# A change to a kernel

A Trainium2 kernel in raw Bass. Each change is traced through the code before it is run; then its result is given, and at the end why.

## The inputs

From the reference program:

~~~python
kernel_name = 'mk_adaln_d2_jaxref_r8_2ca892'
~~~

The reference program's inputs, by name, type and shape:

~~~text
L0_attn_x: float32 [2, 2048, 128]
L0_attn_Wq: float32 [128, 128]
L0_attn_Wk: float32 [128, 128]
L0_attn_Wv: float32 [128, 128]
L0_attn_Wo: float32 [128, 128]
L0_attn_alpha_raw: float32 [1, 16, 1, 1]
L0_attn_beta_raw: float32 [1, 16, 1, 1]
L0_ffn_Wqkv: float32 [6, 128, 3072]
L0_ffn_q_scale: float32 [6, 64]
L0_ffn_k_scale: float32 [6, 64]
L0_ffn_Wo: float32 [6, 1024, 128]
L0_ffn_ln_g: float32 [6, 128]
L0_ffn_ln_b: float32 [6, 128]
L0_ffn_W1: float32 [6, 128, 682]
L0_ffn_b1: float32 [6, 682]
L0_ffn_W2: float32 [6, 341, 128]
L0_ffn_b2: float32 [6, 128]
L0_c: float32 [2, 128]
L0_wmod: float32 [128, 768]
L1_attn_ln1_w: float32 [128]
L1_attn_ln1_b: float32 [128]
L1_attn_q_w: float32 [64, 128]
L1_attn_q_b: float32 [64]
L1_attn_k_w: float32 [64, 128]
L1_attn_k_b: float32 [64]
L1_attn_v_w: float32 [128, 128]
L1_attn_v_b: float32 [128]
L1_attn_o_w: float32 [128, 128]
L1_attn_o_b: float32 [128]
L1_attn_ln2_w: float32 [128]
L1_attn_ln2_b: float32 [128]
L1_attn_f1_w: float32 [512, 128]
L1_attn_f1_b: float32 [512]
L1_attn_f2_w: float32 [128, 512]
L1_attn_f2_b: float32 [128]
L1_ffn_wqkv: float32 [2, 128, 1536]
L1_ffn_q_scale: float32 [2, 64]
L1_ffn_k_scale: float32 [2, 64]
L1_ffn_wo: float32 [2, 512, 128]
L1_ffn_ln_g: float32 [2, 128]
L1_ffn_ln_b: float32 [2, 128]
L1_ffn_w1: float32 [2, 128, 682]
L1_ffn_b1: float32 [2, 682]
L1_ffn_w2: float32 [2, 341, 128]
L1_ffn_b2: float32 [2, 128]
L1_c: float32 [2, 128]
L1_wmod: float32 [128, 768]
~~~

## The kernel

This version passes the check below. Parts that the changes do not touch are left out, as marked.

~~~python
from contextlib import ExitStack, contextmanager
from dataclasses import dataclass
import numpy as np
import concourse.bass as bass
from concourse import mybir
from concourse.bass import ds
F32, BF16, I32 = mybir.dt.float32, mybir.dt.bfloat16, mybir.dt.int32
ACT = mybir.ActivationFunctionType
ALU = mybir.AluOpType
AX = mybir.AxisListType
LN_EPS = 1e-5
TILES = 32
ROWS = 2 * 2049
class Steps:
    def __init__(self, eng, sem):
        self.eng, self.sem, self.base, self.n = eng, sem, 0, 0
    def __call__(self, ins, settle=True):
        self.n += 1
        ins.then_inc(self.sem, 1)
        if settle:
            self.eng.wait_ge(self.sem, self.base + self.n)
        return self.base + self.n
    def settle(self):
        self.eng.wait_ge(self.sem, self.base + self.n)
    def turn(self, before, i, per):
        self.base, self.n = before + i * per, 0
@contextmanager
def stage_semaphores(nc, prefix):
    taken = []
    def take(name):
        taken.append(nc.alloc_semaphore(name=f"{prefix}_{name}"))
        return taken[-1]
    yield take
    nc.clear_and_free_semaphores(taken)
    nc.all_engine_barrier()
def wait(eng, sem, value):
    if not isinstance(value, int) or value > 0:
        eng.wait_ge(sem, value)
# ... lines 39 to 44 left out
def inverse_root(step, nc, out, x, half, tmp, newtons=3):
    step(nc.vector.tensor_scalar(out.bitcast(I32), x.bitcast(I32), -0.5, 1597463007.0, ALU.mult, ALU.add))
    step(nc.vector.tensor_scalar(half, x, -0.5, None, ALU.mult))
    for _ in range(newtons):
        step(nc.vector.tensor_tensor(tmp, out, out, ALU.mult))
        step(nc.vector.tensor_tensor(tmp, tmp, half, ALU.mult))
        step(nc.vector.scalar_tensor_tensor(out, tmp, 1.5, out, ALU.add, ALU.mult))
def group_stats(nc, dve, step, x, mean, rstd, bufs):
    st, mv, var, half, tmp = bufs
    for g in range(8):
# ... lines 55 to 59 left out
        step(nc.vector.tensor_scalar(var[:, 4 * g:4 * g + 4], mv[:, :, 1], LN_EPS, None, ALU.add))
    inverse_root(step, nc, rstd[:, :], var[:, :], half[:, :], tmp[:, :])
def modulated_group(nc, step, x, mean, rstd, out, mods, g, layer, part, done):
    for j in range(4):
        T = 4 * g + j
        step(nc.vector.tensor_scalar(out[:, j, :], x[:, T, :], mean[:, T:T + 1], rstd[:, T:T + 1], ALU.subtract, ALU.mult), settle=(j == 3))
    k = g // 4 + 2 * layer
# ... lines 67 to 124 stand in the diff
        keep = lambda n, shape, dt=F32: ctx.enter_context(nc.sbuf_tensor(f"da_{n}", shape, dt))
        mem = keep("mem", [128, 64, 128])
        ident = keep("ident", [128, 128])
        block01 = keep("block01", [128, 16])
        trans_a = keep("trans_a", [128, DH, N_SUB])
# ... lines 130 to 136 stand in the diff
            h = sb("h", [128, 2, 4, 128])
            w3 = sb("w3", [128, 384])
            qs = sb("qs", [128, SUB, 128])
            ks = sb("ks", [128, SUB, 128])
            vs = sb("vs", [128, SUB, H, DH + 1])
            state = sb("state", [128, 2, DH, 128])
# ... lines 143 to 148 stand in the diff
            ones_set = sem("ones_set")
            state_init, factors = sem("state_init"), sem("factors")
            multiplied, summed, outer, updated = ([sem(f"{n}_{part}") for part in ("decay", "write")] for n in ("multiplied", "summed", "outer", "updated"))
            k_forget = hT[:, :].rearrange("p (t d) -> p t d", t=SUB)
            def over_rows(k):
                return k.rearrange("p (h e o) -> p e h o", e=DH, o=1).to_broadcast([128, DH, H, DH])
            def blocks(a):
                return a.rearrange("p e (h r) -> p e h r", r=DH)
# ... lines 157 to 170 stand in the diff
                    sp.wait_ge(ones_set, 1)
                    sp.dma_start(qkv_dram[2].rearrange("(s t) d -> s t d", t=SUB), vs[:, :, :, :].rearrange("s t h e -> s t (h e)")).then_inc(stored, 16)
                    sp.wait_ge(stored, 32)
                    sp.wait_ge(k_normed, 1)
                    sp.dma_start(qkv_dram[1].rearrange("(s t) d -> s t d", t=SUB), ks[:, :, :]).then_inc(stored, 16)
# ... lines 176 to 182 stand in the diff
                        for i in range(4):
                            last = nc.tensor.transpose(ps[g % 2][:, 128 * i:128 * i + 128], h[:, g % 2, i, :], ident[:, :])
                        last.then_inc(hT_ps, 1)
                    pe.wait_ge(hT_done, 8)
                    for t in range(SUB):
                        wait(pe, q_out, t - 3)
                        wait(pe, v_out, t - 3)
                        nc.tensor.matmul(ps[2 + t % 4][:, 0:384], hT[:, t:4096:SUB], w3[:, :], start=True, stop=True).then_inc(proj_ps, 1)
                    for t in range(SUB):
                        for part in range(2):
                            pe.wait_ge(multiplied[part], t + 1)
                            for e in range(DH):
                                last = nc.tensor.matmul(ps[2 + part][:, 0:128], ident[:, :], prod[:, part, e, :], start=(e == 0), stop=(part == 0 and e == DH - 1))
                            if part == 1:
                                last = nc.tensor.matmul(ps[3][:, 0:128].rearrange("p (h d) -> p h d", d=DH), ident[:, :], vs[:, t, :, 0:DH], start=False, stop=True)
                            last.then_inc(summed[part], 1)
                    pe.wait_ge(state_done, 1)
                    pe.wait_ge(v_out, SUB)
                    for j in range(4):
                        wait(pe, tr_done, 2 * (j - 1))
                        for i in range(4):
                            n = 4 * j + i
                            last = nc.tensor.transpose(ps[j % 2][:, 128 * i:128 * i + 128], (state[:, 0, n, :] if n < DH else prod[:, 1, n - DH, :]), ident[:, :])
# ... lines 206 to 212 stand in the diff
                        act.wait_ge(hT_ps, g + 1)
                        nc.scalar.activation(hT[:, 512 * g:512 * g + 512], ps[g % 2][:, :], ACT.Copy).then_inc(hT_done, 1)
                    for t in range(SUB):
                        act.wait_ge(proj_ps, t + 1)
                        nc.scalar.activation(qs[:, t, :], ps[2 + t % 4][:, 0:128], ACT.Copy).then_inc(q_out, 1)
                        nc.scalar.activation(ks[:, t, :], ps[2 + t % 4][:, 128:256], ACT.Copy).then_inc(k_out, 1)
                        nc.scalar.activation(vs[:, t, :, 0:DH], ps[2 + t % 4][:, 256:384].rearrange("p (h e) -> p h e", e=DH), ACT.Copy).then_inc(v_out, 1)
                    for j in range(4):
                        act.wait_ge(tr_ps, j + 1)
                        dst = (trans_a if j < 2 else trans_b)[:, 4 * (j % 2):4 * (j % 2) + 4, :]
                        nc.scalar.activation(dst, ps[j % 2][:, :].rearrange("p (i s) -> p i s", i=4), ACT.Copy).then_inc(tr_done, 2)
                @block.gpsimd
                def _(pool):
                    nc.gpsimd.memset(vs[:, :, :, DH:DH + 1], 1.0).then_inc(ones_set, 1)
# ... lines 227 to 234 stand in the diff
                    dve.wait_ge(sig_exp, 2)
                    for v, f in ((alpha, -0.5), (beta, 2.0)):
# ... lines 237 to 246 stand in the diff
                    step(nc.vector.tensor_scalar(rk_x[:, :], rk_x[:, :], 1e-24, None, ALU.max))
                    inverse_root(step, nc, rk[:, :], rk_x[:, :], rk_half[:, :], rk_tmp[:, :])
                    kg = kf.rearrange("p (g e) -> p g e", e=DH)
                    rkg = rk[:, :].rearrange("p (g o) -> p g o", o=1).to_broadcast([128, SUB * H, DH])
                    nc.vector.tensor_tensor(kg, kg, rkg, ALU.mult).then_inc(k_normed, 1)
                    dve.wait_ge(k_normed, 1)
                    dve.wait_ge(v_out, SUB)
                    dve.wait_ge(stored, 32)
                    vb = vs[:, :, :, 0:DH]
                    per_head = lambda a: a[:, :].rearrange("p (o h u) -> p o h u", o=1, u=1).to_broadcast([128, SUB, H, DH])
                    nc.vector.tensor_tensor(vb, vb, per_head(beta), ALU.mult).then_inc(factors, 1)
                    nc.vector.tensor_tensor(k_forget.rearrange("p t (h e) -> p t h e", e=DH), ks[:, :, :].rearrange("p t (h e) -> p t h e", e=DH), per_head(alpha), ALU.mult).then_inc(factors, 1)
                    step(nc.vector.memset(state[:, :, :, :], 0.0))
                    for e in range(DH):
                        nc.vector.memset(blocks(state[:, 0, :, :])[:, e, :, e], 1.0).then_inc(state_init, 1)
                    dve.wait_ge(state_init, DH)
                    dve.wait_ge(factors, 2)
                    def multiply(part, t):
                        wait(dve, updated[part], t)
                        nc.vector.tensor_tensor(blocks(prod[:, part, :, :]), blocks(state[:, part, :, :]), over_rows(k_forget[:, t, :]), ALU.mult).then_inc(multiplied[part], 1)
                    def update(part, t):
                        dve.wait_ge(summed[part], t + 1)
                        u = ps[2 + part][:, 0:128].rearrange("p (o h r) -> p o h r", o=1, r=DH).to_broadcast([128, DH, H, DH])
                        nc.vector.tensor_tensor(blocks(prod[:, part, :, :]), u, over_rows(ks[:, t, :]), ALU.mult).then_inc(outer[part], 1)
                        dve.wait_ge(outer[part], t + 1)
                        nc.vector.tensor_tensor(state[:, part, :, :], state[:, part, :, :], prod[:, part, :, :], ALU.add).then_inc(updated[part], 1)
                    multiply(0, 0)
                    for t in range(SUB):
                        multiply(1, t)
                        update(0, t)
                        if t + 1 < SUB:
                            multiply(0, t + 1)
                        update(1, t)
                    for part in range(2):
                        dve.wait_ge(updated[part], SUB)
                    step(nc.vector.tensor_copy(prod[:, 1, :, :].rearrange("p d (h e) -> p e h d", e=DH), blocks(state[:, 1, :, :])))
                    dve.sem_inc(state_done, 1)
        with ExitStack() as c3:
            sb = lambda n, shape, dt=F32: c3.enter_context(nc.sbuf_tensor(f"da_{n}", shape, dt))
            ps = [c3.enter_context(nc.psum_tensor(f"da_psb{i}", [128, 512], F32)) for i in range(4)]
# ... lines 287 to 290 left out
            m_init, a_built, m_ps, m_done, wide, wide_ps, mem_done, seq = (sem("c_" + n) for n in ("m_init", "a_built", "m_ps", "m_done", "wide", "wide_ps", "mem_done", "seq"))
            with nc.Block() as block:
                @block.gpsimd
                def _(pool):
                    def emit(s, par):
                        wait(pool, m_ps, 2 * (s - 1))
                        for b in range(2):
                            src = trans_a[:, :, ds(64 * b + s, 1)].rearrange("p e (o n) -> p (n o) e", o=1).to_broadcast([128, 16, DH])
                            nc.gpsimd.tensor_tensor(a_bd[:, par, b, :].rearrange("p (h e) -> p h e", e=DH), src,
                                                    block01[:, :].rearrange("p (h o) -> p h o", o=1).to_broadcast([128, 16, DH]), ALU.mult).then_inc(a_built, 1)
                    pairs(pool, 64, emit)
                @block.tensor
                def _(pe):
                    pe.wait_ge(m_init, 1)
                    def emit(s, par):
                        for b in range(2):
                            pe.wait_ge(a_built, 2 * s + b + 1)
                            wait(pe, m_done, 2 * (s - 1) + b + 1)
                            nc.tensor.matmul(ps[b][:, 0:DH], a_bd[:, par, b, :], mT[:, b, ds(s, 1), :].rearrange("p o d -> p (o d)"),
                                             start=True, stop=True).then_inc(m_ps, 1)
                    pairs(pe, 64, emit)
                    for n in range(16):
                        pe.wait_ge(wide, n + 1)
                        wait(pe, mem_done, n - 1)
                        for i in range(4):
                            last = nc.tensor.transpose(ps[2 + n % 2][:, 128 * i:128 * i + 128], m_bd[:, n % 2, i, :], ident[:, :])
                        last.then_inc(wide_ps, 1)
                @block.scalar
                def _(act):
                    for n in range(16):
                        act.wait_ge(wide_ps, n + 1)
                        nc.scalar.activation(mem[:, 4 * n:4 * n + 4, :], ps[2 + n % 2][:, :].rearrange("p (i c) -> p i c", i=4), ACT.Copy).then_inc(mem_done, 1)
                @block.vector
                def _(dve):
                    step = Steps(dve, seq)
                    step(nc.vector.tensor_scalar(tenth[:, :], block01[:, :], 0.1, None, ALU.mult))
                    nc.vector.memset(mT[:, :, 0:1, :], 0.0).then_inc(m_init, 1)
                    def emit(s, par):
                        for b in range(2):
                            dve.wait_ge(m_ps, 2 * s + b + 1)
                            nc.vector.tensor_tensor(mT[:, b, ds(s + 1, 1), :].rearrange("p o d -> p (o d)"), ps[b][:, 0:DH],
                                                    trans_b[:, :, ds(64 * b + s, 1)].rearrange("p d n -> p (d n)"), ALU.add).then_inc(m_done, 1)
                    pairs(dve, 64, emit)
                    dve.wait_ge(m_done, 128)
                    dve.wait_ge(m_init, 1)
                    for n in range(16):
                        wait(dve, wide_ps, n - 1)
                        for i in range(4):
                            c = 4 * n + i
                            src = mT[:, c // 32, 2 * (c % 32), :]
                            last = nc.vector.tensor_tensor(m_bd[:, n % 2, i, :].rearrange("p (h d) -> p h d", d=DH),
                                                           src.rearrange("p (o d) -> p o d", o=1).to_broadcast([128, 16, DH]),
                                                           tenth[:, :].rearrange("p (h o) -> p h o", o=1).to_broadcast([128, 16, DH]), ALU.mult)
                        last.then_inc(wide, 1)
        with ExitStack() as c4:
# ... lines 346 to 362 left out
            S = {n: sem("t_" + n) for n in (
# ... lines 364 to 389 left out
            with nc.Block() as block:
                @block.sync
                def _(sp):
                    sp.dma_start(w_o[:, :], w_oT).then_inc(S["const"], 16)
                    sp.dma_start(causal[:, :], tables["causal64"]).then_inc(S["const"], 16)
                    sp.dma_start(ident_bf[:, :], tables["ident_bf"]).then_inc(S["const"], 16)
                    for i in range(-1, TILES + LAST):
                        t = i + 1
                        if live(t):
                            wait(sp, S["padded"], count(t - 2))
                            wait(sp, S["attq_ps"], count(t - 2))
                            sp.dma_start(q_in[:, t % 2, :], qkv_dram[0][t * 128:t * 128 + 128, :]).then_inc(qk_loaded[t % 2], 16)
                            sp.dma_start(k_in[:, t % 2, :], qkv_dram[1][t * 128:t * 128 + 128, :]).then_inc(qk_loaded[t % 2], 16)
                        t = i - 2
                        if live(t):
                            wait(sp, S["o_done"], count(t - 2))
                            for half_ in range(2):
                                sp.dma_start(v_in[64 * half_:64 * half_ + 64, t % 2, :, :],
                                             qkv_dram[2][t * 128:t * 128 + 128, :].rearrange("(c k) d -> k c d", c=2)).then_inc(v_loaded[t % 2], 16)
                @block.gpsimd
                def _(pool):
                    pool.wait_ge(S["zeroed"], 2)
                    for i in range(TILES + 2):
                        t = i
                        if live(t):
                            pool.wait_ge(qk_loaded[t % 2], loads(t, 32))
                            wait(pool, S["kT_ps"], count(t - 2))
                            nc.gpsimd.tensor_copy(q_pad[:, t % 2, :, 0:DH], q_in[:, t % 2, :].rearrange("p (h e) -> p h e", e=DH))
                            nc.gpsimd.tensor_copy(k_pad[:, t % 2, :, 0:DH], k_in[:, t % 2, :].rearrange("p (h e) -> p h e", e=DH)).then_inc(S["padded"], 1)
                        t = i - 2
                        if live(t):
                            wait(pool, S["o_done"], count(t - 2))
                            nc.gpsimd.tensor_copy(mem_t[:, t % 2, :, :], mem[:, 2 * t:2 * t + 2, :]).then_inc(S["mem_ready"], 1)
                @block.tensor
                def _(pe):
# ... lines 425 to 490 left out
                    def prob_transposes(i):
                        t = i - 2
                        if live(t):
                            wait(pe, S["kT_done"], count(i))
                            wait(pe, S["pT_done"], count(t - 1, 2))
                            pe.wait_ge(S["exped"], count(t, 2))
# ... lines 497 to 518 left out
                def _(act):
                    def emit(i):
                        if live(i):
                            act.wait_ge(S["qT_ps"], i + 1)
                            wait(act, S["s_done"], i - 1)
                            nc.scalar.activation(q_T[:, i % 2, :], t_ps[0][:, :], ACT.Copy).then_inc(S["qT_done"], 1)
# ... lines 525 to 528 left out
                        nc.scalar.activation(att_q[:, i % 4, a:b], o_ps[:, 0, 256 + a:256 + b], ACT.Copy).then_inc(S["attq_done"], 1)
                        if live(i):
                            act.wait_ge(S["kT_ps"], i + 1)
                            nc.scalar.activation(k_T[:, i % 2, :], t_ps[1][:, :], ACT.Copy).then_inc(S["kT_done"], 1)
                        t = i - 2
                        if live(t):
                            wait(act, S["o_done"], t)
                            for j in range(2):
                                act.wait_ge(S["pT_ps"], 2 * t + j + 1)
                                nc.scalar.activation(p_T[:, j, :, :], t_ps[j][:, :].rearrange("p (h q) -> p h q", h=4), ACT.Copy).then_inc(S["pT_done"], 1)
                        t = i - 1
                        if live(t):
                            for h in range(2):
                                act.wait_ge(S["shifted"], 2 * t + h + 1)
                                ph = p[:, t % 2, 2 * h:2 * h + 2, :, :]
                                nc.scalar.activation(ph, ph, ACT.Exp, scale=float(DH) ** -0.5).then_inc(S["exped"], 1)
# ... lines 545 to 547 left out
                def _(dve):
                    def normalise(i):
                        t = i - 3
                        if live(t):
                            dve.wait_ge(S["o_done"], t + 1)
                            wait(dve, S["scaled"], t)
                            nc.vector.reciprocal(recip[:, :, :].rearrange("x p (j h) -> x j p h", j=2), O_VIEW[:, :, :, :, 8]).then_inc(S["rec_done"], 1)
# ... lines 555 to 569 left out
                    def shift(i):
                        t = i - 1
                        if live(t):
                            dve.wait_ge(S["s_done"], t + 1)
                            wait(dve, S["pT_ps"], 2 * (t - 2) + 2)
                            for h in range(2):
# ... lines 576 to 579 left out
                                wide = neg_max[:, 2 * h:2 * h + 2, :].rearrange("x h (g o) -> x h g o", o=1).to_broadcast([128, 2, 4, 64])
# ... lines 581 to 590 left out
def feed_stage(nc, name, xr, mods, layer, z, x_rows):
    with ExitStack() as ctx:
        sb = lambda n, shape, dt=F32: ctx.enter_context(nc.sbuf_tensor(f"{name}_{n}", shape, dt))
        sem = ctx.enter_context(stage_semaphores(nc, name))
        st, mv = sb("st", [128, 4, 6]), sb("mv", [128, 4, 2])
        mean, var, rstd, half, tmp = (sb(n, [128, 32]) for n in ("mean", "var", "rstd", "half", "tmp"))
        seq, h_ready = sem("seq"), sem("h_ready")
        stored = [sem("stored0"), sem("stored1")]
        with nc.Block() as block:
            @block.vector
            def _(dve):
                step = Steps(dve, seq)
                group_stats(nc, dve, step, xr, mean, rstd, (st, mv, var, half, tmp))
                for g in range(8):
                    modulated_group(nc, step, xr, mean, rstd, z[:, 4 * g:4 * g + 4, :], mods, g, layer, 1, h_ready)
            @block.sync
            def _(sp):
                for g in range(8):
                    sp.wait_ge(h_ready, g + 1)
                    r = 512 * g + g // 4 + 1
                    sp.dma_start(x_rows[r:r + 512, :].rearrange("(t p) d -> p t d", p=128), z[:, 4 * g:4 * g + 4, :]).then_inc(stored[g % 2], 16)
                for j in range(2):
                    sp.wait_ge(stored[j], 64)
def residual_stage(nc, name, xr, mods, k0, z, out=None):
    with ExitStack() as ctx:
        sem = ctx.enter_context(stage_semaphores(nc, name))
        scaled, added, stored = sem("scaled"), sem("added"), sem("stored")
        with nc.Block() as block:
            @block.sync
            def _(sp):
                if out is not None:
                    for g in range(8):
                        sp.wait_ge(added, g + 1)
                        t = 4 * (g % 4)
                        sp.dma_start(out[g // 4].rearrange("(t p) d -> p t d", p=128)[:, t:t + 4, :], xr[:, 4 * g:4 * g + 4, :]).then_inc(stored, 16)
                    sp.wait_ge(stored, 128)
            @block.vector
            def _(dve):
                for g in range(8):
                    k = k0 + g // 4
                    z4 = z[:, 4 * g:4 * g + 4, :]
                    nc.vector.tensor_tensor(z4, z4, mods[:, k:k + 1, 5, :].to_broadcast([128, 4, 128]), ALU.mult).then_inc(scaled, 1)
                for g in range(8):
                    dve.wait_ge(scaled, g + 1)
                    x4 = xr[:, 4 * g:4 * g + 4, :]
                    nc.vector.tensor_tensor(x4, x4, z[:, 4 * g:4 * g + 4, :], ALU.add).then_inc(added, 1)
def linear_block_stage(nc, xr, mods, z, x_rows, W, tables):
    F, NT, NG = 64, TILES, TILES // 4
    with ExitStack() as ctx:
        sb = lambda n, shape, dt=F32: ctx.enter_context(nc.sbuf_tensor(f"la_{n}", shape, dt))
        pb = lambda n, shape=(128, 512): ctx.enter_context(nc.psum_tensor(f"la_{n}", list(shape), F32))
        sem = ctx.enter_context(stage_semaphores(nc, "la"))
# ... lines 643 to 670 left out
        S = {n: sem(n) for n in names}
        pool_steps = sem("pool_steps")
        stored = [sem("stored0"), sem("stored1")]
# ... lines 674 to 688 left out
        with nc.Block() as block:
            @block.sync
            def _(sp):
                for dst, src in loads:
                    sp.dma_start(dst, src).then_inc(S["const"], 16)
                for g in range(NG):
                    sp.wait_ge(S["z_done"], g + 1)
                    r = 512 * g + g // 4 + 1
                    sp.dma_start(x_rows[r:r + 512, :].rearrange("(t p) d -> p t d", p=128), four(z, g)).then_inc(stored[g % 2], 16)
                for j in range(2):
                    sp.wait_ge(stored[j], 16 * NG // 2)
            @block.tensor
            def _(pe):
# ... lines 702 to 790 left out
            def _(act):
# ... lines 792 to 853 left out
            def _(pool):
# ... lines 855 to 883 left out
            def _(dve):
                step = Steps(dve, S["seq"])
# ... lines 886 to 959 left out
def local_block_stage(nc, name, depth, heads, window, x, x_rows, mid_rows, v_rows, weights, tables):
    U = heads // 2
    W = window
# ... lines 963 to 965 left out
    HU = U // 2
# ... lines 967 to 975 left out
    with ExitStack() as ctx:
        sb = lambda n, shape, dt=F32: ctx.enter_context(nc.sbuf_tensor(f"{name}_{n}", shape, dt))
        pb = lambda n, shape=(128, 512), dt=F32: ctx.enter_context(nc.psum_tensor(f"{name}_{n}", list(shape), dt))
        sem = ctx.enter_context(stage_semaphores(nc, name))
# ... lines 980 to 992 left out
        x_in = sb("x_in", [128, 2, 128])
# ... lines 994 to 1035 left out
        S = {n: sem(n) for n in (
            "consts_in", "zeroed",
            "rep_in", "wq_in0", "wq_in1", "wv_in0", "wv_in1", "wo_in", "wf_in", "wd_in", "xin_in0", "xin_in1", "rot_in0", "rot_in1", "fin_in", "mid_stored", "new_stored",
            "v_stored00", "v_stored01", "v_stored10", "v_stored11", "v2_in00", "v2_in01", "v2_in10", "v2_in11", "sp_turn",
            "xT_ps", "proj_ps", "qkT_ps", "v_ps", "score_ps", "pT_ps", "pv_ps", "oT_ps", "y_ps", "fT_ps", "gate_ps", "up_ps", "down_ps",
            "sq_done", "val_done", "xT_done", "qkT_done", "kprev_done", "exp_done", "pT_done", "oT_done", "logs", "root_done",
# ... lines 1042 to 1129 left out
        with nc.Block() as block:
            @block.sync
            def _(sp):
                W_ = weights
# ... lines 1134 to 1155 left out
                def load_scales(k):
# ... lines 1157 to 1160 left out
                    for j, nm in enumerate(("q_scale", "k_scale")):
                        src = W_[nm]
# ... lines 1163 to 1267 left out
            def _(pe):
# ... lines 1269 to 1474 left out
            def _(act):
                nc.scalar.preload_act_table_set("natural_log_exp_and_others")
                def load_projections(k, h):
                    n = 128 * HU
                    src = weights["qkv"][layer_of(k, 0), :, :].rearrange("p (j n) -> p j n", j=3)
# ... lines 1480 to 1501 left out
                def out_copy(k, T, hf):
                    t, h = item(T, hf, AT_OUT)
                    if live(k, t):
                        act.wait_ge(S["oT_ps"], halves(k, t, h))
                        wait(act, S["y_ps"], tiles_(k, t - 1))
                        nc.scalar.activation(outT[:, HU * h:HU * h + HU, :], ps_t[1][:, 0:128 * HU].rearrange("x (u q) -> x u q", u=HU), ACT.Copy).then_inc(S["oT_done"], 1)
                def roots(k, T):
                    t = T - TO_ROOT
                    if live(k, t):
                        act.wait_ge(S["clamped"], tiles_(k, t))
                        wait(act, S["root_done"], tiles_(k, t - 1))
                        nc.scalar.activation(nw_l[:, :], nw_x[:, :], ACT.Ln, scale=2.0).then_inc(S["logs"], 1)
                        act.wait_ge(S["logs"], tiles_(k, t))
                        wait(act, S["normed"], halves(k, t - 2, 1))
                        nc.scalar.activation(rnorm[:, t % 2, :], nw_l[:, :], ACT.Exp, scale=-0.5).then_inc(S["root_done"], 1)
                def val_copy(k, T, hf):
                    t, h = item(T, hf, AT_VAL)
                    if live(k, t):
# ... lines 1520 to 1525 left out
                        src = ps_v[hf][:, 0:128 * HU].rearrange("x (u p d) -> x u p d", u=HU, p=2)
                        v = val[:, tp, h, :, 0:64]
                        dst = v.rearrange("x (p u) d -> x u p d", p=2) if NB == 4 else v.rearrange("x (u p) d -> x u p d", p=2)
                        nc.scalar.activation(dst, src, ACT.Copy).then_inc(S["val_done"], 1)
                def exponentials(k, T, hf):
                    t, h = item(T, hf, AT_SOFTMAX)
                    if live(k, t):
                        act.wait_ge(S["shifted"], halves(k, t, h))
                        nc.scalar.activation(probs[:, h, :], probs[:, h, :], ACT.Exp).then_inc(S["exp_done"], 1)
                def prob_copy(k, T, hf):
                    t, h = item(T, hf, AT_PV)
                    if live(k, t):
                        act.wait_ge(S["pT_ps"], halves(k, t, h))
                        wait(act, S["pv_ps"], halves(k, t, h - 1))
                        nc.scalar.activation(probsT[:, :, :], ps_t[2 - NS][:, :].rearrange("x (i q) -> x i q", i=4), ACT.Copy).then_inc(S["pT_done"], 1)
                def input_copy(k, T):
                    t = T - TO_XT
                    if live(k, t):
# ... lines 1544 to 1546 left out
                        nc.scalar.activation(xT[:, t % 2, :], ps_x[:, 0:128], ACT.Copy).then_inc(S["xT_done"], 1)
                def previous_keys(k, T):
                    t = T - TO_ROOT
                    if live(k, t) and live(k, t - 1):
# ... lines 1551 to 1553 left out
                        nc.scalar.activation(qkT[:, mine, :, 0:W], qkT[:, before, :, 128:128 + W], ACT.Copy, scale=frame[:, 0:1]).then_inc(S["kprev_done"], 1)
                def deviation_roots(k, T):
                    t0 = T - TO_LN
                    if live(k, t0):
# ... lines 1558 to 1560 left out
                        nc.scalar.activation(f_r[:, :], f_l[:, :], ACT.Exp, scale=-0.5).then_inc(S["ln_root"], 1)
# ... lines 1562 to 1569 left out
                def affine(k, T):
                    t0 = T - TO_FT
                    if live(k, t0):
# ... lines 1573 to 1577 left out
                        nc.scalar.activation(f_normT[:, :], ps_x[:, 0:256], ACT.Identity, bias=ln_gb[:, 1:2], scale=ln_gb[:, 0:1]).then_inc(S["fT_done"], 1)
                def gates(k, T):
                    t0 = T - TO_UP
                    if live(k, t0):
                        for c, (c0, cn) in enumerate(CH):
                            act.wait_ge(S["gate_ps"], groups_(k, t0, 2, 1 + c // 2))
                            wait(act, S["hidden_done"], groups_(k, t0 - 2))
                            nc.scalar.activation(gate[0:cn, c, :], ps_gate[c][0:cn, :], ACT.Gelu, bias=b_up[0:cn, 1, c:c + 1], scale=1.0).then_inc(S["gelu_done"], 1)
# ... lines 1586 to 1625 left out
            def _(dve):
# ... lines 1627 to 1635 left out
                def normalise(k, T, hf):
                    t, h = item(T, hf, AT_OUT)
                    if live(k, t):
# ... lines 1639 to 1641 left out
                        nc.vector.reciprocal(sums, O_VIEW[:, :, :, 64]).then_inc(S["rec_done"], 1)
# ... lines 1643 to 1647 left out
                def shift(k, T, hf):
                    t, h = item(T, hf, AT_SOFTMAX)
                    if live(k, t):
# ... lines 1651 to 1657 left out
                        wide = neg_max[:, h, :].rearrange("x (p u o) -> x p u o", p=2, o=1).to_broadcast([128, 2, HU, 2 * W])
                        nc.vector.tensor_tensor(dst, S_VIEW, wide, ALU.add).then_inc(S["shifted"], 1)
                def rotate(k, T, hf, s):
                    t, h = item(T, hf, AT_PROJ)
                    if live(k, t):
# ... lines 1663 to 1672 left out
                        nc.vector.tensor_tensor(R4(sin_part[:, j % 2, :]), qkp[:, :, :, ::-1, :], cs[:, :, 1, :, :, :].to_broadcast([128, 2, 4, 2, 32]), ALU.mult).then_inc(S["rotated"], 1)
                        nc.vector.tensor_reduce(sumsq[:, t % 2, j, :], squares[:, j % 2, :].rearrange("x (g d) -> x g d", g=8), AX.X, ALU.add).then_inc(S["ss_done"], 1)
# ... lines 1675 to 1681 left out
                def add_output(k, T):
                    t = T - TO_OUT
                    if live(k, t):
                        dve.wait_ge(S["y_ps"], tiles_(k, t))
                        x_t = x[:, ds(tile_of(k, t), 1), :].rearrange("p o d -> p (o d)")
                        nc.vector.tensor_tensor(x_t, ps_q[0][:, 0:128], x_t, ALU.add).then_inc(S["mid_done"], 1)
                def deviations(k, T):
                    t0 = T - TO_LN
                    if live(k, t0):
# ... lines 1691 to 1702 left out
                        nc.vector.tensor_tensor(f_x[:, :], f_x[:, :], mean_var[:, :, 1], ALU.add).then_inc(S["var_done"], 1)
# ... lines 1704 to 1719 left out
                def add_group(k, T):
                    t0 = T - TO_DOWN
                    if live(k, t0):
# ... lines 1723 to 1725 left out
                        nc.vector.tensor_tensor(x_g, ps_x[:, 256:512], x_g, ALU.add).then_inc(S["new_done"], 1)
# ... lines 1727 to 1741 left out
            def _(pool):
# ... lines 1743 to 1762 left out
                def add_parts(k, T, hf, s):
                    t, h = item(T, hf, AT_PROJ)
                    if live(k, t):
# ... lines 1766 to 1768 left out
                        nc.gpsimd.tensor_tensor(qk[:, t % 2, h, s, :], cos_part[:, j % 2, :], sin_part[:, j % 2, :], ALU.add).then_inc(S["added"], 1)
# ... lines 1770 to 1778 left out
                def deviation_refine(k, T):
                    t0 = T - TO_LN
                    if live(k, t0):
# ... lines 1782 to 1789 left out
                        nc.gpsimd.tensor_tensor(f_a[:, :], f_a[:, :], three_halves[:, 0:2], ALU.add).then_inc(S["ln_chain"], 1)
# ... lines 1791 to 1807 left out
                bodies(pool, emit)
def two_layer_kernel(nc, t, out):
    dram = lambda n, shape: nc.dram_tensor(n, shape, F32, kind="Internal").ap()
    qkv = [dram(f"l0_{n}", [4096, w]) for n, w in (("q", 128), ("k", 128), ("v", 144))]
    v_rows = [dram(f"v_rows{l}", [2, 2, w + 128, n]) for l, w, n in ((0, 32, 520), (1, 64, 260))]
    x_rows, mid_rows = dram("x_rows", [ROWS, 128]), dram("mid_rows", [ROWS, 128])
    with ExitStack() as ctx:
# ... lines 1815 to 1823 stand in the diff
        local_block_stage(nc, "L0", 6, 16, 32, z, x_rows, mid_rows, v_rows[0], {k: t["L0_ffn_" + v] for k, v in names.items()}, t)
# ... lines 1825 to 1841 stand in the diff
    angle = (np.arange(n, dtype=np.float32)[:, None] * inv[None, :]).astype(np.float32).astype(np.float64)
    base = (half.astype(np.float64) + 0.4 * dim) / (1.4 * dim)
    scale = base[None, :] ** ((np.arange(n) % 128 - 64) / (window // 2))[:, None]
    out = np.zeros((n, 2, 2, dim))
    for a, f in ((0, 8.0 * np.sqrt(2.0) * scale), (1, np.sqrt(2.0) / scale)):
        out[:, a, 0, :] = np.tile(np.cos(angle) * f, 2)
        out[:, a, 1, :] = np.concatenate([-np.sin(angle) * f, np.sin(angle) * f], 1)
    frame = np.tile(base, 4) ** (128 / (window // 2))
    return out.reshape(n, 256).astype(np.float32), frame.reshape(128, 1).astype(np.float32)
def window_masks(window, tiles):
    r, c = np.arange(128)[:, None], np.arange(2 * window)[None, :]
    near = (c >= r % window) & (c <= r % window + window)
    m = np.zeros((tiles, 128, 2 * window), np.float32)
# ... lines 1855 to 1857 left out
def shape_constants():
    p = np.arange(128)
    c = {"ident": np.eye(128, dtype=np.float32), "ident_bf": np.eye(128, dtype=np.float32).astype(mybir.dt.np(BF16)),
         "zeros": np.zeros((16, 128), np.float32), "zero_rows": np.zeros((64, 520), np.float32), "block01": (p[:, None] // 8 == np.arange(16)[None, :]).astype(np.float32),
# ... lines 1862 to 1867 left out
def kernel(**inputs):
# ... lines 1869 to 1872 left out
    arrays = {}
    for name, a in inputs.items():
# ... lines 1875 to 1877 left out
        arrays[name] = np.ascontiguousarray(a)
    arrays.update(shape_constants())
    t = {n: nc.dram_tensor("in_" + n, a.shape, mybir.dt.from_np(a.dtype), kind="ExternalInput").ap() for n, a in arrays.items()}
# ... lines 1881 to 1884 left out
~~~

## The check

Each version is built for the chip and then run in the instruction-level simulator with its race detector on. The run must end, and the outputs must be finite and agree with the reference within bounds. A version can fail by a data race, a semaphore race, a deadlock, NaN or inf, wrong values, a read of memory that it has not written, or a refusal by the build. The simulator fills memory that was never written with NaN and refuses most reads of bytes that still belong to an earlier tile.

## Change 1, to the kernel above

~~~diff
--- before.py
+++ after.py
@@ -67,58 +67,7 @@
     vec = lambda i: mods[:, k:k + 1, 3 * part + i, :].to_broadcast([128, 4, 128])
     step(nc.vector.tensor_tensor(out, out, vec(1), ALU.mult))
     nc.vector.tensor_tensor(out, out, vec(0), ALU.add).then_inc(done, 1)
-def modulation_stage(nc, mods, c_rows, w_mod):
-    with ExitStack() as ctx:
-        sb = lambda n, shape, dt=F32: ctx.enter_context(nc.sbuf_tensor(f"mod_{n}", shape, dt))
-        sem = ctx.enter_context(stage_semaphores(nc, "mod"))
-        c = sb("c", [128, 4])
-        e = sb("e", [128, 4])
-        silu = sb("silu", [128, 4])
-        wide = sb("wide", [128, 4, 128])
-        w = sb("w", [128, 2, 768])
-        sign = sb("sign", [128, 128])
-        mag = sb("mag", [128, 128])
-        ps = [[ctx.enter_context(nc.psum_tensor(f"mod_ps{k}{j}", [128, 512], F32)) for j in range(2)] for k in range(4)]
-        loaded, exped, wide_done, product, seq = sem("loaded"), sem("exped"), sem("wide_done"), sem("product"), sem("seq")
-        with nc.Block() as block:
-            @block.sync
-            def _(sp):
-                for l in range(2):
-                    sp.dma_start(w[:, l, :], w_mod[l]).then_inc(loaded, 16)
-                    for b in range(2):
-                        sp.dma_start(c[:, 2 * l + b:2 * l + b + 1], c_rows[l][b, :].rearrange("(p o) -> p o", o=1)).then_inc(loaded, 16)
-            @block.scalar
-            def _(act):
-                act.wait_ge(loaded, 96)
-                nc.scalar.activation(e[:, :], c[:, :], ACT.Exp, scale=-1.0).then_inc(exped, 1)
-            @block.tensor
-            def _(pe):
-                pe.wait_ge(loaded, 96)
-                pe.wait_ge(wide_done, 1)
-                for k in range(4):
-                    for j in range(2):
-                        last = nc.tensor.matmul(ps[k][j][:, 0:384], wide[:, k, :], w[:, k // 2, 384 * j:384 * j + 384], start=True, stop=True)
-                last.then_inc(product, 1)
-            @block.vector
-            def _(dve):
-                step = Steps(dve, seq)
-                dve.wait_ge(exped, 1)
-                step(nc.vector.tensor_scalar(e[:, :], e[:, :], 1.0, None, ALU.add))
-                step(nc.vector.reciprocal(e[:, :], e[:, :]))
-                step(nc.vector.tensor_tensor(silu[:, :], e[:, :], c[:, :], ALU.mult))
-                nc.vector.tensor_copy(wide[:, :, :], silu[:, :].rearrange("p (k o) -> p k o", o=1).to_broadcast([128, 4, 128])).then_inc(wide_done, 1)
-                dve.wait_ge(product, 1)
-                for k in range(4):
-                    for j in range(2):
-                        src = ps[k][j]
-                        out = mods[:, k, 3 * j:3 * j + 3, :]
-                        step(nc.vector.tensor_copy(out[:, 0, :], src[:, 0:128]))
-                        step(nc.vector.tensor_scalar(out[:, 1, :], src[:, 128:256], 1.0, None, ALU.add))
-                        step(nc.vector.tensor_scalar(sign[:, :], src[:, 256:384], 0.0, 2.0, ALU.is_ge, ALU.mult))
-                        step(nc.vector.tensor_scalar(mag[:, :], src[:, 256:384], -1.0, 0.25, ALU.mult, ALU.max))
-                        step(nc.vector.scalar_tensor_tensor(mag[:, :], src[:, 256:384], 0.25, mag[:, :], ALU.max, ALU.max))
-                        step(nc.vector.scalar_tensor_tensor(out[:, 2, :], sign[:, :], -1.0, mag[:, :], ALU.add, ALU.mult))
-def delta_attention_stage(nc, x_dram, xr, mods, w_qkvT, w_oT, alpha_raw, beta_raw, tables, qkv_dram):
+def delta_attention_stage(nc, x_dram, xr, mods, c_rows, w_mod, cleared, w_qkvT, w_oT, alpha_raw, beta_raw, tables, qkv_dram):
     H, DH, SUB, N_SUB = 16, 8, 32, 128
     with ExitStack() as ctx:
         sem = ctx.enter_context(stage_semaphores(nc, "da"))
@@ -130,7 +79,8 @@
         trans_b = keep("trans_b", [128, DH, N_SUB])
         with ExitStack() as c2:
             sb = lambda n, shape, dt=F32: c2.enter_context(nc.sbuf_tensor(f"da_{n}", shape, dt))
-            ps = [c2.enter_context(nc.psum_tensor(f"da_psa{i}", [128, 512], F32)) for i in range(8)]
+            banks = c2.enter_context(nc.psum_tensor("da_psa", [128, 8, 512], F32))
+            ps = [banks[:, i, :] for i in range(8)]
             hT = sb("hT", [128, 4096])
             st, mv = sb("st", [128, 4, 6]), sb("mv", [128, 4, 2])
             mean, var, rstd, half, tmp = (sb(n, [128, 32]) for n in ("mean", "var", "rstd", "half", "tmp"))
@@ -143,6 +93,11 @@
             prod = sb("prod", [128, 2, DH, 128])
             rk, rk_half, rk_tmp, rk_x = (sb(n, [128, SUB * H]) for n in ("rk", "rk_half", "rk_tmp", "rk_x"))
             alpha, beta = sb("alpha", [128, H]), sb("beta", [128, H])
+            mod_in, x_in, exped, wide_done, product, mods_done, rows_cleared = (sem(n) for n in ("mod_in", "x_in", "exped", "wide_done", "product", "mods_done", "rows_cleared"))
+            c_in, c_exp, silu = sb("c_in", [128, 4]), sb("c_exp", [128, 4]), sb("silu", [128, 4])
+            w_m = state[:, :, :, :].rearrange("p a e x -> p (a e x)")[:, 0:1536].rearrange("p (l n) -> p l n", l=2)
+            wide = rk[:, :].rearrange("p (k d) -> p k d", k=4)
+            sign, mag = prod[:, 0, :, :], prod[:, 1, :, :]
             loaded, seq, h_ready, hT_ps, hT_done = (sem(n) for n in ("loaded", "seq", "h_ready", "hT_ps", "hT_done"))
             proj_ps, q_out, k_out, v_out, sig_exp = (sem(n) for n in ("proj_ps", "q_out", "k_out", "v_out", "sig_exp"))
             k_normed, stored, state_done, tr_ps, tr_done = (sem(n) for n in ("k_normed", "stored", "state_done", "tr_ps", "tr_done"))
@@ -157,14 +112,22 @@
             with nc.Block() as block:
                 @block.sync
                 def _(sp):
+                    for l in range(2):
+                        for b in range(2):
+                            sp.dma_start(c_in[:, 2 * l + b:2 * l + b + 1], c_rows[l][b, :].rearrange("(p o) -> p o", o=1)).then_inc(mod_in, 16)
+                        sp.dma_start(w_m[:, l, :], w_mod[l]).then_inc(mod_in, 16)
                     for b in range(2):
-                        sp.dma_start(xr[:, 16 * b:16 * b + 16, :], x_dram[b].rearrange("(t p) d -> p t d", p=128)).then_inc(loaded, 16)
+                        sp.dma_start(xr[:, 16 * b:16 * b + 16, :], x_dram[b].rearrange("(t p) d -> p t d", p=128)).then_inc(x_in, 16)
                     sp.dma_start(ident[:, :], tables["ident"]).then_inc(loaded, 16)
                     sp.dma_start(block01[:, :], tables["block01"]).then_inc(loaded, 16)
                     for j in range(3):
                         sp.dma_start(w3[:, 128 * j:128 * j + 128], w_qkvT[j]).then_inc(loaded, 16)
                     sp.dma_start(alpha[:, :], alpha_raw.rearrange("a h b c -> (a b c) h").partition_broadcast(128)).then_inc(loaded, 16)
                     sp.dma_start(beta[:, :], beta_raw.rearrange("a h b c -> (a b c) h").partition_broadcast(128)).then_inc(loaded, 16)
+                    for a in cleared:
+                        n = a.shape[0] // 2049
+                        sp.dma_start(a.rearrange("(n r) d -> n r d", r=2049)[:, 0, :], tables["zeros"][0:n, :]).then_inc(rows_cleared, 16)
+                    sp.wait_ge(rows_cleared, 32)
                     sp.wait_ge(q_out, SUB)
                     sp.dma_start(qkv_dram[0].rearrange("(s t) d -> s t d", t=SUB), qs[:, :, :]).then_inc(stored, 16)
                     sp.wait_ge(v_out, SUB)
@@ -176,7 +139,14 @@
                     sp.wait_ge(stored, 48)
                 @block.tensor
                 def _(pe):
-                    pe.wait_ge(loaded, 144)
+                    pe.wait_ge(mod_in, 96)
+                    pe.wait_ge(wide_done, 1)
+                    for k in range(4):
+                        for j in range(2):
+                            last = nc.tensor.matmul(ps[2 * k + j][:, 0:384], wide[:, k, :], w_m[:, k // 2, 384 * j:384 * j + 384], start=True, stop=True)
+                    last.then_inc(product, 1)
+                    pe.wait_ge(loaded, 112)
+                    pe.wait_ge(mods_done, 6)
                     for g in range(8):
                         pe.wait_ge(h_ready, g + 1)
                         wait(pe, hT_done, g - 1)
@@ -206,7 +176,13 @@
                         last.then_inc(tr_ps, 1)
                 @block.scalar
                 def _(act):
-                    act.wait_ge(loaded, 144)
+                    act.wait_ge(mod_in, 96)
+                    nc.scalar.activation(c_exp[:, :], c_in[:, :], ACT.Exp, scale=-1.0).then_inc(exped, 1)
+                    act.wait_ge(product, 1)
+                    by_part = mods[:, :, :, :].rearrange("p k (j i) d -> p (k j) i d", i=3)
+                    nc.scalar.activation(by_part[:, :, 0, :], banks[:, :, 0:128], ACT.Copy).then_inc(mods_done, 1)
+                    nc.scalar.activation(by_part[:, :, 1, :], banks[:, :, 128:256], ACT.Copy, bias=1.0).then_inc(mods_done, 1)
+                    act.wait_ge(loaded, 112)
                     nc.scalar.activation(alpha[:, :], alpha[:, :], ACT.Exp, scale=-1.0).then_inc(sig_exp, 1)
                     nc.scalar.activation(beta[:, :], beta[:, :], ACT.Exp, scale=-1.0).then_inc(sig_exp, 1)
                     for g in range(8):
@@ -227,8 +203,21 @@
                 @block.vector
                 def _(dve):
                     step = Steps(dve, seq)
-                    dve.wait_ge(loaded, 144)
+                    dve.wait_ge(exped, 1)
+                    step(nc.vector.tensor_scalar(c_exp[:, :], c_exp[:, :], 1.0, None, ALU.add))
+                    step(nc.vector.reciprocal(c_exp[:, :], c_exp[:, :]))
+                    step(nc.vector.tensor_tensor(silu[:, :], c_exp[:, :], c_in[:, :], ALU.mult))
+                    nc.vector.tensor_copy(wide[:, :, :], silu[:, :].rearrange("p (k o) -> p k o", o=1).to_broadcast([128, 4, 128])).then_inc(wide_done, 1)
+                    dve.wait_ge(x_in, 32)
                     group_stats(nc, dve, step, xr, mean, rstd, (st, mv, var, half, tmp))
+                    dve.wait_ge(mods_done, 2)
+                    raw = banks[:, :, 256:384]
+                    nc.vector.tensor_scalar(sign, raw, 0.0, 2.0, ALU.is_ge, ALU.mult).then_inc(mods_done, 1)
+                    nc.vector.tensor_scalar(mag, raw, -1.0, 0.25, ALU.mult, ALU.max).then_inc(mods_done, 1)
+                    dve.wait_ge(mods_done, 4)
+                    step(nc.vector.scalar_tensor_tensor(mag, raw, 0.25, mag, ALU.max, ALU.max))
+                    nc.vector.scalar_tensor_tensor(mods[:, :, :, :].rearrange("p k (j i) d -> p (k j) i d", i=3)[:, :, 2, :], sign, -1.0, mag, ALU.add, ALU.mult).then_inc(mods_done, 2)
+                    dve.wait_ge(mods_done, 6)
                     for g in range(8):
                         wait(dve, hT_ps, g - 1)
                         modulated_group(nc, step, xr, mean, rstd, h[:, g % 2, :, :], mods, g, 0, 0, h_ready)
@@ -237,10 +226,10 @@
                         step(nc.vector.tensor_scalar(v[:, :], v[:, :], 1.0, None, ALU.add))
                         step(nc.vector.reciprocal(v[:, :], v[:, :]))
                         step(nc.vector.tensor_scalar(v[:, :], v[:, :], f, None, ALU.mult))
-                    dve.wait_ge(k_out, SUB)
                     flat = prod[:, :, :, :].rearrange("p a e x -> p (a e x)")
                     kf = ks[:, :, :].rearrange("p t d -> p (t d)")
                     for j in range(2):
+                        dve.wait_ge(k_out, SUB // 2 * (j + 1))
                         part = slice(2048 * j, 2048 * j + 2048)
                         step(nc.vector.tensor_tensor(flat, kf[:, part], kf[:, part], ALU.mult))
                         step(nc.vector.tensor_reduce(rk_x[:, 256 * j:256 * j + 256], flat.rearrange("p (g e) -> p g e", e=DH), AX.X, ALU.add))
@@ -1815,9 +1804,7 @@
         mods = ctx.enter_context(nc.sbuf_tensor("mods", [128, 4, 6, 128], F32))
         xr = ctx.enter_context(nc.sbuf_tensor("xr", [128, TILES, 128], F32))
         z = ctx.enter_context(nc.sbuf_tensor("z", [128, TILES, 128], F32))
-        zero_rows(nc, (x_rows, mid_rows), t["zeros"])
-        modulation_stage(nc, mods, [t["L0_c"], t["L1_c"]], [t["L0_wmod"], t["L1_wmod"]])
-        delta_attention_stage(nc, t["L0_attn_x"], xr, mods, [t["L0_attn_WqT"], t["L0_attn_WkT"], t["L0_attn_WvT"]], t["L0_attn_WoT"],
+        delta_attention_stage(nc, t["L0_attn_x"], xr, mods, [t["L0_c"], t["L1_c"]], [t["L0_wmod"], t["L1_wmod"]], (x_rows, mid_rows), [t["L0_attn_WqT"], t["L0_attn_WkT"], t["L0_attn_WvT"]], t["L0_attn_WoT"],
                               t["L0_attn_alpha_raw"], t["L0_attn_beta_raw"], t, qkv)
         feed_stage(nc, "feed0", xr, mods, 0, z, x_rows)
         names = dict(qkv="Wqkv", out="Wo", w1="W1", w2="W2", b1="b1", b2="b2", ln_g="ln_g", ln_b="ln_b", q_scale="q_scale", k_scale="k_scale")
@@ -1825,17 +1812,6 @@
         linear_block_stage(nc, xr, mods, z, x_rows, {k[8:]: v for k, v in t.items() if k.startswith("L1_attn_")}, t)
         local_block_stage(nc, "L1", 2, 8, 64, z, x_rows, mid_rows, v_rows[1], {k: t["L1_ffn_" + v.lower()] for k, v in names.items()}, t)
         residual_stage(nc, "res1", xr, mods, 2, z, out)
-def zero_rows(nc, arrays, zeros):
-    with stage_semaphores(nc, "zr") as sem, nc.Block() as block:
-        stored = sem("stored")
-        @block.sync
-        def _(sp):
-            total = 0
-            for a in arrays:
-                n = a.shape[0] // 2049
-                sp.dma_start(a.rearrange("(n r) d -> n r d", r=2049)[:, 0, :], zeros[0:n, :]).then_inc(stored, 16)
-                total += 16
-            sp.wait_ge(stored, total)
 def rotary_table(window, n=2048, dim=64):
     half = np.arange(0, dim, 2, dtype=np.float32)
     inv = (np.float32(1.0) / np.float32(10000.0) ** (half / np.float32(dim))).astype(np.float32)
~~~

### Trace

1. The hunks, in order.
- `modulation_stage` is removed, with its semaphores and closing barrier; `delta_attention_stage` gains `c_rows`, `w_mod`, `cleared`.
- Eight PSUM tensors become one `banks` [128, 8, 512]; `ps[i]` is bank i.
- Seven new semaphores; `c_in`, `c_exp`, `silu`; aliases `w_m` in `state`, `wide` in `rk`, `sign`/`mag` in `prod`.
- Sync: six loads on `mod_in`, `xr` moved to `x_in`, zero rows on `rows_cleared`.
- Tensor: eight matmuls into banks 0 to 7; waits `loaded` 112, `mods_done` 6.
- Scalar: Exp into `c_exp`, two copies from `banks` into `mods`.
- Vector: SiLU chain, gate from `banks[:, :, 256:384]`.
- The `k_out` wait moves into the `j` loop.
- The caller drops two calls; `zero_rows` is deleted.

2. DMA counts. `mod_in`: 4 + 2 DMAs, 96. `x_in`: 2, 32. `loaded`: ident, block01, three of `w3`, alpha, beta, 7 × 16 = 112; the old 144 included the two `xr` loads. `rows_cleared`: two arrays, 32. Each wait names the full total, so no subset of completions meets it.

3. Waits that went away. VectorE lost `loaded >= 144`. It reads `xr` after `dve.wait_ge(x_in, 32)`, and alpha and beta after `dve.wait_ge(sig_exp, 2)`, which follows `act.wait_ge(loaded, 112)`. The removed barrier ordered `mods` before `modulated_group`; `dve.wait_ge(mods_done, 6)` takes that role. The zero rows complete at `sp.wait_ge(rows_cleared, 32)`, inside a stage that ends in barriers before `feed_stage`.

4. Shapes. `state` holds 2·8·128 = 2048 floats per partition; `w_m` takes 1536 as [128, 2, 768]. `rk` is [128, 512], so `wide` is [128, 4, 128]. `sign`, `mag` and `raw` are all [128, 8, 128]. Matmul (k, j) writes bank 2k + j: (0,0) bank 0, (1,1) bank 3, (3,1) bank 7. `by_part` index (k j) is 2k + j and selects `mods[:, k, 3j + i, :]`, as in the old `out`. Each matmul writes 384 fp32 columns with `start=True, stop=True`, inside one 2 KiB bank. All reads stay in columns 0:384, which are written. New SBUF is three [128, 4] tensors, so no sum is needed.

5. Can `mods_done` be met by different increments? ScalarE adds 1 + 1. VectorE adds nothing before `wait_ge(mods_done, 2)`, so 2 means both copies. `sign` and `mag` give 3 and 4; the last increment (+2) is issued after `wait_ge(mods_done, 4)` and a settled `step`, so 4 means both. The value 6 needs all five instructions. Each waited value has one meaning.

6. Do two engines meet on a bank? ScalarE reads banks 0 to 7 after `act.wait_ge(product, 1)`. Only the last matmul carries the increment; the Trainium skill, "PSUM — Partial Sum Buffer", states that matmuls start and complete in program order, so 1 covers all eight. That page also counts a ScalarE read against a VectorE read as a collision. VectorE reads `raw` only after `mods_done >= 2`, when both ScalarE reads are complete. TensorE's first transpose into `ps[0]` follows `pe.wait_ge(mods_done, 6)`, after the last read of `raw`. ScalarE's next PSUM read waits on `hT_ps`. The banks pass from engine to engine without overlap.

7. The VectorE gate chain. `sign` and `mag` write `prod[:, 0]` and `prod[:, 1]`, disjoint. The third instruction reads `mag` after the wait for 4; the fourth reads it after the settle. Each has one PSUM tensor input at most. `silu` is read by `tensor_copy` after a settled `step`. `c_in` reaches VectorE through `exped`, which follows `mod_in >= 96`. The values match the old per-bank formulas term by term.

8. Do the aliases outlive their use? `w_m` and `wide` are last read by the matmuls that raise `product`; ScalarE waits on it and raises `mods_done`, on which VectorE waits. `memset(state)` and `inverse_root` into `rk` come after that wait. `flat` overwrites `prod` after `dve.wait_ge(mods_done, 6)`. Every alias is written under the same tensor (DMA into `state`, copy into `rk`, tensor_scalar into `prod`) before its first read.

9. The moved `k_out` wait. `kf` has 128 floats per t. j = 0: columns 0:2048 are t = 0..15, wait 16. j = 1: columns 2048:4096 are t = 16..31, wait 32. Only ScalarE increments `k_out`, one per t, on a strict FIFO queue, so 16 covers t = 0..15. During j = 0 ScalarE writes `ks[:, 16:]`, disjoint from the read. `flat` and `rk_x` are touched by VectorE alone at that time. The in-place scaling of `kg` comes after the wait for 32. TensorE's reuse of banks 2 to 5 rests on `q_out` and `v_out`, unchanged.

10. Is there a cycle? Sync loads need nothing. Order: `mod_in` → `exped` → `wide_done` → `product` → `mods_done` 2, 4, 6 → `h_ready` 1 → `hT_ps` 1. VectorE runs `group_stats` between `wide_done` and `mods_done >= 2`, needing only `x_in`. ScalarE raises `sig_exp` after the copies, needing only `loaded`. For g = 0, 1 the `hT_ps` wait is skipped; g = 7 waits for 6, reachable. No wait points backward.

11. Legality of new operands. The Trainium skill, "Advanced Engine Details and Errata", states that trn2 allows one instruction to read several PSUM banks, which covers `banks[:, :, 0:128]`; its bank step is 512 elements along the partition, 1024 elements are read. The tensor is 8 × 2 KiB = 16384 bytes, exactly the partition, the same total as the eight tensors before. `ACT.Copy, bias=1.0` is new: the Trainium skill, "ScalarE: Activation LUTs", gives `func(scale * in + bias)` with the bias allowed as an immediate, which yields x + 1 as the old `ALU.add` did. How the builder treats a bias on Copy is not printed. Seven semaphores are added; the list for the last part of the stage is left out, and the visible count, about sixty, is far below 256.

12. Weighing. No race, ambiguous wait, cycle or unwritten read follows from the printed lines. The riskiest new access is TensorE's transpose into `ps[0]` and `ps[1]` over the modulation products that ScalarE and VectorE read, closed by `pe.wait_ge(mods_done, 6)`; next is the read of `raw`, closed by `dve.wait_ge(mods_done, 2)`. The residual doubt is the builder's handling of the biased Copy and the eight-bank tensor. The version is expected to pass.

Verdict before the run: it passes the check (chance of passing: 80 in 100).

### Result

The version passed the check. It also gave the right result on a Trainium2 chip.

## Why change 1 passed

A near version failed with a data race:

~~~text
PsumBankConflict: PSUM bank conflict (core 0): DVE READ(da_psa) and the earlier Activation READ(da_psa) both use PSUM bank 0, partitions 0-31, and nothing orders them: the earlier instruction is Activation instruction #3 and engine DVE is only synchronized with Activation instructions through #1.
Prior Instruction I-862 : ACT Activation out=[dt.float32@mods_set+128:[[3072, 128], [384, 8], [1, 128]]] in=[dt.float32@da_psa_set+128:[[4096, 128], [512, 8], [1, 128]], 1, 1, 0] func=ActivationFunctionType.Copy  update:S[da_mods_done]++1
[cut]
~~~

From that version to this one:

~~~diff
--- before.py
+++ after.py
@@ -211,5 +211,5 @@
                     dve.wait_ge(x_in, 32)
                     group_stats(nc, dve, step, xr, mean, rstd, (st, mv, var, half, tmp))
-                    dve.wait_ge(product, 1)
+                    dve.wait_ge(mods_done, 2)
                     raw = banks[:, :, 256:384]
                     nc.vector.tensor_scalar(sign, raw, 0.0, 2.0, ALU.is_ge, ALU.mult).then_inc(mods_done, 1)
~~~

The most exposed place is `banks`: ScalarE and VectorE both read all eight banks once the matmuls raise `product`. ScalarE copies `banks[:, :, 0:128]` and `banks[:, :, 128:256]`; VectorE reads `raw = banks[:, :, 256:384]`. The columns are disjoint and both engines only read.

The deciding rule is the one from the PSUM page cited in step 6: two engines on one bank and quadrant at once collide, reads against reads and disjoint columns included. The message applies the same rule.

`dve.wait_ge(mods_done, 2)` keeps it right. VectorE adds nothing to `mods_done` before that wait, so 2 means both ScalarE copies are complete.

The near version has `dve.wait_ge(product, 1)` there, the same signal that releases ScalarE, so nothing orders the two readers. The message names I-862, a Copy from `da_psa_set+128` with pattern `[512, 8], [1, 128]`: the second copy, Activation #3. VectorE is synchronized only through #1, the Exp that raises `exped`. The VectorE read is cut from the message; it is likely the `tensor_scalar` into `sign`, the first reader of `raw`.

TensorE's reuse of the banks is held by `pe.wait_ge(mods_done, 6)`. The near version on a chip: not run.

The trace in hindsight. Steps 5 and 6 decided it: step 5 showed that `mods_done >= 2` means both ScalarE copies, and step 6 applied the read-against-read collision rule to `raw`. Step 12 ranked that read second, behind the transposes; it is the access that the near version broke.

The result settles both doubts of steps 11 and 12: the builder accepts `ACT.Copy, bias=1.0` and the eight-bank tensor `da_psa`, and the chip run gave the right result. The semaphore total in step 11 rested partly on left-out lines, and steps 3 and 10 took the left-out body of `group_stats` to need only `x_in`.

To carry over. When a change splits the evacuation of PSUM between ScalarE and VectorE, check that the second reader waits on the first reader's completion and not merely on the matmul's semaphore; disjoint columns of one bank and quadrant still collide.
